# A change to a kernel

A Trainium2 kernel in Tile for eight cores. Each change is traced through the code before it is run; then its result is given, and at the end why.

## The inputs

From the reference program:

~~~python
kernel_name = 'mk_prb_d1_jaxref_r8_84eb24'
~~~

The reference program's inputs, by name, type and shape, before any split over the cores:

~~~text
L0_attn_hidden_states: bfloat16 [2, 1024, 256]
L0_attn_basis_q: bfloat16 [64, 256]
L0_attn_phase_q: bfloat16 [256, 64]
L0_attn_amp_q: bfloat16 [256, 64]
L0_attn_basis_k: bfloat16 [64, 256]
L0_attn_phase_k: bfloat16 [256, 64]
L0_attn_amp_k: bfloat16 [256, 64]
L0_attn_basis_v: bfloat16 [64, 256]
L0_attn_phase_v: bfloat16 [256, 64]
L0_attn_amp_v: bfloat16 [256, 64]
L0_attn_basis_o: bfloat16 [64, 256]
L0_attn_phase_o: bfloat16 [256, 64]
L0_attn_amp_o: bfloat16 [256, 64]
L0_ffn_w_norm: bfloat16 [256]
L0_ffn_w_router: bfloat16 [256, 32]
L0_ffn_w_gate: bfloat16 [32, 256, 176]
L0_ffn_w_up: bfloat16 [32, 256, 176]
L0_ffn_w_down: bfloat16 [32, 176, 256]
L0_ffn_sw_gate: bfloat16 [256, 704]
L0_ffn_sw_up: bfloat16 [256, 704]
L0_ffn_sw_down: bfloat16 [704, 256]
L0_ffn_w_shared_gate: bfloat16 [256, 1]
~~~

## The kernel

This version passes the check below. Parts that the changes do not touch are left out, as marked.

~~~python
import numpy as np
import concourse.bass as bass
import concourse.tile as tile
from concourse import mybir
F32 = mybir.dt.float32
BF = mybir.dt.bfloat16
I32 = mybir.dt.int32
U32 = mybir.dt.uint32
ACT = mybir.ActivationFunctionType
ALU = mybir.AluOpType
AX = mybir.AxisListType
ET = mybir.EngineType
PSUM = bass.MemoryType.PSUM
DRAM = bass.MemoryType.DRAM
MAGIC = 12582912.0
H = 256
MAT = "qkvo"
def input_shard_spec():
    ep = ("core_a", "core_b", "hbm")
    return {
        "L0_ffn_w_gate": (ep, None, None),
        "L0_ffn_w_up": (ep, None, None),
        "L0_ffn_w_down": (ep, None, None),
    }
def _layout(parts):
    offs, n = {}, 0
    for name, w in parts:
        offs[name] = (n, w)
        n += w
    return offs, n
CB, NCB = _layout([("ident", 128), ("nident", 128), ("tris", 128), ("ones", 128), ("iota32", 32)])
CF, NCF = _layout([("iota16", 16), ("iota8", 8), ("tok", 16), ("mE", 32), ("mHi", 128), ("Esel", 4),
                   ("gE", 32), ("krow", 1), ("mhalf", 16), ("hm", 4)])
def _consts():
    p = np.arange(128)
    cb = np.zeros((128, NCB), np.float32)
    cf = np.zeros((128, NCF), np.float32)
    def put(a, lay, name, v):
        o, w = lay[name]
        a[:, o:o + w] = v
# ... lines 41 to 55 left out
    e = np.arange(32)
    put(cf, CF, "gE", (e // 4 * 512 + e % 4)[None, :])
    put(cf, CF, "krow", (p % 32 == 16).astype(np.float32)[:, None])
    put(cf, CF, "mhalf", -0.5)
    put(cf, CF, "hm", (p[:, None] // 32 == np.arange(4)[None, :]).astype(np.float32))
    return cb, cf
def kernel(tc, ins, outs):
    nc = tc.nc
    I = {k.replace("L0_ffn_", "").replace("L0_attn_", ""): v for k, v in ins.items()}
# ... lines 65 to 69 left out
    cf_d = nc.inline_tensor(cf_np, name="own_cf")
    groups = [list(range(8))]
    xflat = I["hidden_states"].rearrange("b s h -> (b s) h")
    with (
        tc.tile_pool(name="w", bufs=1) as wp,
        tc.tile_pool(name="d", bufs=1, space=DRAM) as dp,
        tc.tile_pool(name="psS", bufs=2, space=PSUM) as psS,
        tc.tile_pool(name="psT", bufs=2, space=PSUM) as psT,
        tc.tile_pool(name="psV", bufs=1, space=PSUM) as psV,
        tc.tile_pool(name="psM", bufs=1, space=PSUM) as psM,
        tc.tile_pool(name="work", bufs=2) as wk,
        tc.manual_schedule(engines={ET.PE, ET.DVE, ET.Activation}),
    ):
        def T(shape, dt, name):
            return wp.tile(shape, dt, name=name)
        xb = T([128, 4, 2, H], BF, "xb")
# ... lines 86 to 89 left out
        cf = T([128, NCF], F32, "cf")
# ... lines 91 to 95 left out
        wg = T([128, 4, 2, 176], BF, "wg")
        wu = T([128, 4, 2, 176], BF, "wu")
        wd = T([88, 4, 2, H], BF, "wd")
        def ld_ph(eng, i):
            eng.dma_start(out=ph[:, i], in_=I[f"phase_{MAT[i]}"].rearrange("(a p) h -> p a h", p=128))
        def ld_am(eng, i):
            eng.dma_start(out=am[:, i], in_=I[f"amp_{MAT[i]}"].rearrange("(a p) h -> p a h", p=128))
        def ld_bas(eng, i):
            eng.dma_start(out=bas[:, i], in_=I[f"basis_{MAT[i]}"][:, :])
        dmy = T([128, 1], F32, "dmy")
        nc.vector.memset(dmy[:], 0.0)
        ld_ph(nc.scalar, 1)
        ld_ph(nc.scalar, 0)
        nc.scalar.dma_start(out=cb[:], in_=cb_d[:, :])
        nc.scalar.dma_start(out=cf[:], in_=cf_d[:, :])
        nc.scalar.activation(out=dmy[:], in_=dmy[:], func=ACT.Sin)
        base = (pid // 4) * 1024
        for i in range(4):
            row = base + ((pid + i) % 4) * 256
            nc.sync.dma_start(
                out=xb[:, i], in_=xflat[bass.ds(row, 256), :].rearrange("(p j) h -> p j h", j=2))
        ld_am(nc.gpsimd, 1)
        ld_am(nc.gpsimd, 0)
        ld_bas(nc.sync, 1)
        ld_bas(nc.sync, 0)
        ld_ph(nc.gpsimd, 2)
        ld_ph(nc.gpsimd, 3)
        ld_am(nc.gpsimd, 2)
        ld_am(nc.gpsimd, 3)
        nc.sync.dma_start(out=wn[:], in_=I["w_norm"].rearrange("(a p) -> p a", p=128))
        nc.sync.dma_start(out=wr[:, :, 0:32], in_=I["w_router"].rearrange("(a p) e -> p a e", p=128))
        nc.sync.dma_start(out=wr[:, :, 32:33], in_=I["w_shared_gate"].rearrange("(a p) e -> p a e", p=128))
        ld_bas(nc.sync, 2)
        ld_bas(nc.sync, 3)
        nc.sync.dma_start(out=swg[:], in_=I["sw_gate"].rearrange("(a p) f -> p a f", p=128))
        nc.sync.dma_start(out=swu[:], in_=I["sw_up"].rearrange("(a p) f -> p a f", p=128))
        nc.sync.dma_start(out=swd[:, 0:5], in_=I["sw_down"][0:640].rearrange("(a p) h -> p a h", p=128))
        nc.sync.dma_start(out=swd[:64, 5], in_=I["sw_down"][640:704])
        for e in range(4):
            nc.sync.dma_start(out=wg[:, e], in_=I["w_gate"][e].rearrange("(a p) f -> p a f", p=128))
            nc.sync.dma_start(out=wu[:, e], in_=I["w_up"][e].rearrange("(a p) f -> p a f", p=128))
        for e in range(4):
            nc.sync.dma_start(out=wd[:, e], in_=I["w_down"][e].rearrange("(f p) h -> p f h", p=88))
        def C(name, n=128):
            lay, t = (CB, cb) if name in CB else (CF, cf)
            o, w = lay[name]
            return t[:n, o:o + w]
        def pM(name):
            return psM.tile([128, 512], F32, tag="M", name=name)
        def pT(name):
            return psT.tile([128, 512], F32, tag="T", name=name)
        def pS(name):
            return psS.tile([128, 1024], F32, tag="S", name=name)
        wt = T([64, 2, 16, 32], BF, "wt")
        Va = T([128, 8, 16, 17], BF, "Va")
        Mz = T([128, 2, 4, 128], BF, "Mz")
        nc.gpsimd.memset(wt[:], 0.0)
        nc.gpsimd.memset(Mz[:], 0.0)
        nc.gpsimd.memset(Va[:, :, :, 16:17], 1.0)
        y = T([128, 512], F32, "y")
        kk = T([128, 512], F32, "kk")
        sn = T([128, 512], F32, "sn")
        W = T([128, 4, 2, 64], BF, "W")
        def cos_a(i2):
            c = slice(i2 * 256, i2 * 256 + 256)
            src = ph[:, 2 * i2:2 * i2 + 2].rearrange("p a b c -> p (a b c)")
            nc.vector.tensor_scalar(out=y[:, c], in0=src, scalar1=float(1 / (2 * np.pi)), scalar2=0.25,
                                    op0=ALU.mult, op1=ALU.add)
            nc.vector.tensor_scalar(out=kk[:, c], in0=y[:, c], scalar1=MAGIC, scalar2=-MAGIC, op0=ALU.add, op1=ALU.add)
            nc.vector.tensor_tensor(out=y[:, c], in0=y[:, c], in1=kk[:, c], op=ALU.subtract)
            nc.scalar.activation(out=sn[:, c], in_=y[:, c], func=ACT.Sin, scale=6.283185)
        def cos_b(i2):
            c = slice(i2 * 256, i2 * 256 + 256)
            nc.vector.tensor_tensor(out=W[:, 2 * i2:2 * i2 + 2].rearrange("p a b c -> p (a b c)"), in0=sn[:, c],
                                    in1=am[:, 2 * i2:2 * i2 + 2].rearrange("p a b c -> p (a b c)"), op=ALU.mult)
        st = T([128, 8, 6], F32, "st")
        mv = T([128, 8, 2], F32, "mv")
        va = T([128, 8], F32, "va")
        rstd = T([128, 8], F32, "rstd")
        def powmh(o, i_, n):
            nc.gpsimd.tensor_tensor(out=o, in0=i_, in1=C("mhalf")[:, 0:n], op=ALU.pow)
        def xstats(i):
            for t in (2 * i, 2 * i + 1):
                nc.vector.bn_stats(out=st[:, t], in_=xb[:, t // 2, t % 2])
                nc.vector.bn_aggr(out=mv[:, t], in_=st[:, t])
            c = slice(2 * i, 2 * i + 2)
            nc.gpsimd.tensor_scalar(out=va[:, c], in0=mv[:, c, 1], scalar1=1e-5, scalar2=None, op0=ALU.add)
            powmh(rstd[:, c], va[:, c], 2)
        xn = T([128, 8, H], BF, "xn")
        xnT = T([128, 2, 1024], BF, "xnT")
        def xnorm(i):
            for t in (2 * i, 2 * i + 1):
                nc.vector.tensor_scalar(out=xn[:, t], in0=xb[:, t // 2, t % 2], scalar1=mv[:, t, 0:1],
                                        scalar2=rstd[:, t:t + 1], op0=ALU.subtract, op1=ALU.mult)
        def xtr(i, eng):
            ps = pT("psx")
            psb = ps[:, 0:256].bitcast(BF).rearrange("p (a t q) -> p a t q", a=2, t=2)
            for a in range(2):
                for t in range(2):
                    nc.tensor.transpose(psb[:, a, t], xn[:, 2 * i + t, a * 128:(a + 1) * 128], C("ident"))
            o = xnT[:, :, i * 256:(i + 1) * 256].rearrange("p a (t q) -> p a t q", t=2)
            if eng == "v":
                nc.vector.tensor_copy(out=o, in_=psb)
            else:
                nc.scalar.copy(o, psb)
        def combined_scale(mvv, rs, n, nm):
            a = T([128, n], F32, "ca" + nm)
            s = T([128, n], F32, "cs" + nm)
            nc.gpsimd.tensor_tensor(out=a[:], in0=rs, in1=rs, op=ALU.mult)
            nc.gpsimd.tensor_tensor(out=a[:], in0=a[:], in1=mvv, op=ALU.mult)
            nc.gpsimd.tensor_scalar(out=a[:], in0=a[:], scalar1=1e-6, scalar2=None, op0=ALU.add)
            powmh(a[:], a[:], n)
            nc.gpsimd.tensor_tensor(out=s[:], in0=a[:], in1=rs, op=ALU.mult)
            return s
        MTg = T([128, 4, 2, 2, 128], BF, "MTg")
        MTvo = T([128, 2, 2, H], BF, "MTvo")
        wt2 = T([64, 2, H], BF, "wt2")
        def w_tr(i2):
            ps = pM("psw")
            psb = ps[:64, 0:256].bitcast(BF)
            for m in range(2):
                for a in range(2):
                    nc.tensor.transpose(psb[:, m * 256 + a * 128:m * 256 + (a + 1) * 128], W[:, 2 * i2 + m, a], C("ident"))
            if i2 == 0:
                nc.scalar.copy(wt[:, :, :, 0:16], psb.rearrange("p (m h d) -> p m h d", m=2, d=16))
            else:
                nc.scalar.copy(wt2[:].rearrange("p m h -> p (m h)"), psb)
        def mt_g(g, ps):
            for m in range(2):
                for a in range(2):
                    c = (2 * m + a) * 128
                    nc.tensor.matmul(ps[:, c:c + 128], lhsT=bas[:, m, a * 128:(a + 1) * 128],
                                     rhs=wt[:, m, 4 * g:4 * g + 4].rearrange("p h d -> p (h d)"), start=True, stop=True)
            nc.scalar.copy(MTg[:, g].rearrange("p m a c -> p (m a c)"), ps[:, 0:512])
        def mt_vo(m, ps):
            for a in range(2):
                nc.tensor.matmul(ps[:, a * 256:(a + 1) * 256], lhsT=bas[:, 2 + m, a * 128:(a + 1) * 128],
                                 rhs=wt2[:, m], start=True, stop=True)
            nc.scalar.copy(MTvo[:, m].rearrange("p a c -> p (a c)"), ps[:, 0:512])
        KT = T([128, 4, 1024], BF, "KT")
        QTc = T([128, 4, 256], BF, "QTc")
        QTm = T([128, 4, 4, 256], BF, "QTm")
        QAc = T([128, 4, 256], BF, "QAc")
        QAm = T([128, 4, 4, 256], BF, "QAm")
        def kproj(g, hf, ps, eng):
            for a in range(2):
                nc.tensor.matmul(ps[:, 0:512], lhsT=MTg[:, g, 1, a], rhs=xnT[:, a, hf * 512:(hf + 1) * 512],
                                 start=(a == 0), stop=(a == 1))
            o = KT[:, g, hf * 512:(hf + 1) * 512]
            if eng == "v":
                nc.vector.tensor_scalar(out=o, in0=ps[:, 0:512], scalar1=C("krow"), scalar2=None, op0=ALU.add)
            else:
                nc.scalar.activation(out=o, in_=ps[:, 0:512], func=ACT.Identity, bias=C("krow"))
        def qproj(g, ps, eng):
            for a in range(2):
                nc.tensor.matmul(ps[:, 0:256], lhsT=MTg[:, g, 0, a], rhs=xnT[:, a, 0:256], start=(a == 0), stop=(a == 1))
            nc.scalar.mul(QTc[:, g], ps[:, 0:256], 0.25)
            for j in range(4):
                eng.tensor_scalar(out=QTm[:, g, j], in0=QTc[:, g], scalar1=C("hm")[:, j:j + 1], scalar2=None, op0=ALU.mult)
        def vproj(t2, ps):
            for t in range(2):
                kt = 2 * t2 + t
                for a in range(2):
                    nc.tensor.matmul(ps[:, t * 256:(t + 1) * 256], lhsT=xnT[:, a, kt * 128:(kt + 1) * 128],
                                     rhs=MTvo[:, 0, a], start=(a == 0), stop=(a == 1))
            nc.scalar.copy(Va[:, 2 * t2:2 * t2 + 2, :, 0:16], ps[:, 0:512].rearrange("p (t h d) -> p t h d", t=2, d=16))
        cos_a(0)
        xstats(0)
        cos_b(0)
        w_tr(0)
        xstats(1)
        xnorm(0)
        mt_g(0, pM("psm0"))
        xtr(0, "s")
        xstats(2)
        xnorm(1)
        xtr(1, "v")
        cos_a(1)
        qproj(0, pM("psq"), nc.vector)
        xstats(3)
        kproj(0, 0, pS("psk"), "s")
        xnorm(2)
        xtr(2, "s")
        cos_b(1)
        xnorm(3)
        xtr(3, "v")
        kproj(0, 1, pS("psk"), "s")
        nc.scalar.activation(out=dmy[:], in_=dmy[:], func=ACT.Exp)
        s_own = None
        xs = T([128, 2, H], BF, "xs")
        xT = T([128, 2, 256], BF, "xT")
        x2T = T([128, 2, 256], BF, "x2T")
# ... lines 288 to 299 left out
        amask = T([128, 8, 2, 32], BF, "amask")
        R = {}
        def rt_pool():
            R["s"] = combined_scale(mv[:, 0:2, 1], rstd[:, 0:2], 2, "o")
            nc.gpsimd.tensor_copy(out=wnf[:], in_=wn[:])
            for a in range(2):
                nc.gpsimd.tensor_scalar(out=wrf[:, a], in0=wr[:, a], scalar1=wnf[:, a:a + 1], scalar2=None, op0=ALU.mult)
            nc.gpsimd.tensor_copy(out=whl[:, 0], in_=wrf[:])
            nc.gpsimd.tensor_tensor(out=whl[:, 1], in0=wrf[:], in1=whl[:, 0], op=ALU.subtract)
            nc.gpsimd.tensor_scalar(out=nmean[:], in0=mv[:, 0:2, 0], scalar1=-1.0, scalar2=None, op0=ALU.mult)
        def rt_xT():
            ps = pM("psxT")
            psb = ps[:, 0:256].bitcast(BF).rearrange("p (a t q) -> p a t q", a=2, t=2)
            for a in range(2):
                for t in range(2):
                    nc.tensor.transpose(psb[:, a, t], xb[:, 0, t, a * 128:(a + 1) * 128], C("ident"))
            nc.scalar.copy(xT[:].rearrange("p a (t q) -> p a t q", t=2), psb)
        def rt_mm():
            ps = pM("psr")
            R["ps"] = ps
# ... lines 320 to 330 left out
                        k += 1
            nc.scalar.copy(csum[:], ps[:, 0:33])
        def rt_top():
            ps, s_own = R["ps"], R["s"]
            for j in range(2):
                nc.vector.scalar_tensor_tensor(out=lg[:, j], in0=csum[:], scalar=nmean[:, j:j + 1],
                                               in1=ps[:, 64 + j * 33:97 + j * 33], op0=ALU.mult, op1=ALU.add)
# ... lines 338 to 346 left out
        def rt_bcast():
            with tc.collective(replica_groups=groups, shared_outs=[amask[:]], sems=1) as cc:
                (recv,) = cc.sems
                inc = cc.remote_dma_broadcast_einops(amask[:], mk[:], remote_sem=recv, repeat="R p j e -> S p R j e")
                cc.wait_inc(recv, inc, acquire=[amask[:]])
        nm0 = T([128, 2], F32, "nm0")
        zs = T([128, 2], F32, "zs")
# ... lines 354 to 356 left out
        sg = T([128, 2], F32, "sg")
# ... lines 358 to 365 left out
        def rt_w2():
            nc.vector.reciprocal(out=rz[:], in_=zs[:])
            for j in range(2):
                nc.gpsimd.tensor_scalar(out=w4[:, j], in0=w4[:, j], scalar1=rz[:, j:j + 1], scalar2=0.5,
                                        op0=ALU.mult, op1=ALU.mult)
        def x2_a():
            for j in range(2):
                nc.vector.tensor_scalar(out=xs[:, j], in0=xb[:, 0, j], scalar1=mv[:, j, 0:1],
                                        scalar2=R["s"][:, j:j + 1], op0=ALU.subtract, op1=ALU.mult)
        def x2_b():
            ps = pM("psx2")
            psb = ps[:, 0:256].bitcast(BF).rearrange("p (a t q) -> p a t q", a=2, t=2)
            for a in range(2):
                for t in range(2):
                    nc.tensor.transpose(psb[:, a, t], xs[:, t, a * 128:(a + 1) * 128], C("ident"))
            for a in range(2):
                nc.scalar.activation(out=x2T[:, a].rearrange("p (t q) -> p t q", t=2), in_=psb[:, a],
                                     func=ACT.Copy, scale=wnf[:, a:a + 1])
# ... lines 384 to 387 left out
        A = T([128, 16, 4, 16], F32, "A")
        B = T([128, 16, 4, 8], F32, "B")
        idx = T([128, 4], I32, "idx")
        xg = T([128, 4, H], BF, "xg")
# ... lines 392 to 431 left out
        o3 = T([64, 16, 8], F32, "o3")
        def po_list():
            ps = pM("psi")
            R["psi"] = ps
            for c in range(16):
                nc.tensor.matmul(ps[:64, 0:32], lhsT=A[:, c].rearrange("p e h -> p (e h)"),
                                 rhs=B[:, c].rearrange("p e h -> p (e h)"), start=(c == 0), stop=(c == 15))
        def po_list2():
            ps = R["psi"]
            nc.vector.tensor_tensor(out=o1[:].rearrange("p e l -> p (e l)"), in0=ps[:64, 0:32], in1=C("mE", 64), op=ALU.mult)
# ... lines 442 to 444 left out
        def po_list3():
            ps = R["psi"]
            nc.tensor.matmul(ps[:, 64:68], lhsT=o3[:].rearrange("p a b -> p (a b)"), rhs=C("Esel", 64), start=True, stop=True)
            nc.vector.tensor_copy(out=idx[:], in_=ps[:, 64:68])
            for e in range(4):
                nc.gpsimd.indirect_dma_start(
                    out=xg[:, e], out_offset=None, in_=xflat,
                    in_offset=bass.IndirectOffsetOnAxis(ap=idx[:, e:e + 1], axis=0))
        Rw = T([128, 2, 32], F32, "Rw")
        R2 = T([128, 2, 32], F32, "R2")
# ... lines 455 to 457 left out
        rowi = T([128, 2, 4], I32, "rowi")
        def own_a():
            pos_own = pos[:].rearrange("p c j e -> p c (j e)")[:, bass.ds(pid_p, 1)]
            nc.gpsimd.tensor_scalar(out=Rw[:].rearrange("p j e -> p (j e)").unsqueeze(1), in0=pos_own, scalar1=127.5,
# ... lines 462 to 465 left out
            nc.gpsimd.tensor_tensor(out=Rw[:], in0=Rw[:], in1=C("gE").unsqueeze(1).to_broadcast([128, 2, 32]), op=ALU.add)
            for j in range(2):
                nc.gpsimd.tensor_tensor(out=eqR[:, j], in0=eq[:, j], in1=Rw[:, j].unsqueeze(1).to_broadcast([128, 4, 32]),
                                        op=ALU.mult)
        def own_b():
            nc.vector.tensor_reduce(out=rows[:], in_=eqR[:], axis=AX.X, op=ALU.add)
            nc.gpsimd.tensor_scalar(out=vld[:], in0=rows[:], scalar1=4095.5, scalar2=None, op0=ALU.is_lt)
# ... lines 473 to 475 left out
        dg = T([128, 2, 4, 128], BF, "dg")
        def own_c():
            for j in range(2):
                for kq in range(4):
                    nc.gpsimd.tensor_scalar(out=dg[:, j, kq], in0=C("ident"), scalar1=w4[:, j, kq:kq + 1], scalar2=None,
                                            op0=ALU.mult)
        stg = T([128, 4, 6], F32, "stg")
        mvg = T([128, 4, 2], F32, "mvg")
        vg = T([128, 4], F32, "vg")
        rg = T([128, 4], F32, "rg")
        xgs = T([128, 4, H], BF, "xgs")
        xgT = T([128, 2, 4, 128], BF, "xgT")
        hT = T([88, 4, 2, 128], BF, "hT")
        Y = T([128, 4, H], BF, "Y")
        th = T([88, 4, 256], F32, "th")
        def ff_st():
            for e in range(4):
                nc.vector.bn_stats(out=stg[:, e], in_=xg[:, e])
                nc.vector.bn_aggr(out=mvg[:, e], in_=stg[:, e])
            nc.gpsimd.tensor_scalar(out=vg[:], in0=mvg[:, :, 1], scalar1=1e-5, scalar2=None, op0=ALU.add)
            powmh(rg[:], vg[:], 4)
            R["sg"] = combined_scale(mvg[:, :, 1], rg[:], 4, "g")
        def ff_x():
            for e in range(4):
                nc.vector.tensor_scalar(out=xgs[:, e], in0=xg[:, e], scalar1=mvg[:, e, 0:1], scalar2=R["sg"][:, e:e + 1],
                                        op0=ALU.subtract, op1=ALU.mult)
        def ff_tr(a):
            ps = pM("psg")
            psb = ps[:, 0:256].bitcast(BF).rearrange("p (e q) -> p e q", e=4)
            for e in range(4):
                nc.tensor.transpose(psb[:, e], xgs[:, e, a * 128:(a + 1) * 128], C("ident"))
            nc.scalar.activation(out=xgT[:, a], in_=psb, func=ACT.Copy, scale=wnf[:, a:a + 1])
        def ff_up(e):
            ps = pM("pse")
            R["pse"] = ps
            psq = ps[:].rearrange("p (u f q) -> p u f q", u=2, f=2)
            for u, wt_ in enumerate((wg, wu)):
                for f in range(2):
                    for a in range(2):
                        nc.tensor.matmul(psq[:88, u, f], lhsT=wt_[:, e, a, f * 88:f * 88 + 88], rhs=xgT[:, a, e],
                                         start=(a == 0), stop=(a == 1))
            nc.scalar.activation(out=th[:, e], in_=ps[:88, 0:256], func=ACT.Tanh, scale=0.5)
        def ff_act(e):
            ps = R["pse"]
            nc.vector.scalar_tensor_tensor(out=th[:, e], in0=th[:, e], scalar=1.0, in1=ps[:88, 0:256],
                                           op0=ALU.add, op1=ALU.mult)
            nc.vector.tensor_tensor(out=hT[:, e].rearrange("p f q -> p (f q)"), in0=th[:, e], in1=ps[:88, 256:512],
                                    op=ALU.mult)
        def ff_dn(e2):
            ps = pM("psy")
            for ee in range(2):
                e = e2 * 2 + ee
                for f in range(2):
                    nc.tensor.matmul(ps[:, ee * 256:(ee + 1) * 256], lhsT=hT[:, e, f], rhs=wd[:, e, f],
                                     start=(f == 0), stop=(f == 1))
            nc.scalar.copy(Y[:, 2 * e2:2 * e2 + 2].rearrange("p e h -> p (e h)"), ps[:])
        ytab = dp.tile([8, 128, 1024], BF, name="ytab")
# ... lines 533 to 548 left out
        def sh_up(f):
            fn = 128 if f < 5 else 64
            ps = pM("pssh")
            R["pssh"] = ps
            for u, wt_ in enumerate((swg, swu)):
                for a in range(2):
                    nc.tensor.matmul(ps[:fn, u * 256:(u + 1) * 256], lhsT=wt_[:, a, f * 128:f * 128 + fn], rhs=x2T[:, a],
                                     start=(a == 0), stop=(a == 1))
            tt = wk.tile([128, 256], F32, tag="tt", name="tt")
            R["tt"] = tt
            nc.scalar.activation(out=tt[:fn], in_=ps[:fn, 0:256], func=ACT.Tanh, scale=0.5)
        def sh_act(f):
            fn = 128 if f < 5 else 64
            ps, tt = R["pssh"], R["tt"]
            nc.vector.scalar_tensor_tensor(out=tt[:fn], in0=tt[:fn], scalar=1.0, in1=ps[:fn, 0:256],
                                           op0=ALU.add, op1=ALU.mult)
            nc.vector.tensor_tensor(out=hs_[:fn, f], in0=tt[:fn], in1=ps[:fn, 256:512], op=ALU.mult)
        def sh_dn():
# ... lines 567 to 569 left out
            for j in range(2):
                for f in range(6):
                    fn = 128 if f < 5 else 64
                    nc.tensor.matmul(ps[:, j * 256:(j + 1) * 256], lhsT=hs_[:fn, f, j * 128:(j + 1) * 128],
                                     rhs=swd[:fn, f], start=(f == 0), stop=(f == 5))
        def sh_acc():
            ps = R["psd"]
            for j in range(2):
                nc.vector.scalar_tensor_tensor(out=acc[:, j], in0=ps[:, j * 256:(j + 1) * 256], scalar=sg[:, j:j + 1],
                                               in1=xx[:, j], op0=ALU.mult, op1=ALU.add)
        attn = T([128, 2, H], BF, "attn")
        rd = T([128, 2, 16], F32, "rd")
        aT = T([128, 2, 256], BF, "aT")
        PTs, PVs = {}, {}
        def a_S(h, qt):
            g, j = divmod(h, 4)
            ps = pS("pss")
            for hf in range(2):
                nc.tensor.matmul(ps[:, hf * 512:(hf + 1) * 512], lhsT=QTm[:, g, j, qt * 128:(qt + 1) * 128],
                                 rhs=KT[:, g, hf * 512:(hf + 1) * 512], start=True, stop=True)
            nc.vector.tensor_reduce(out=Mz[:, qt, g, 32 * j + 16:32 * j + 17], in_=ps[:], axis=AX.X, op=ALU.max)
        def a_QA(g):
            ps = pM("psqa")
            nc.tensor.matmul(ps[:, 0:256], lhsT=C("ident"), rhs=QTc[:, g], start=True, stop=False)
            for qt in range(2):
                nc.tensor.matmul(ps[:, qt * 128:(qt + 1) * 128], lhsT=Mz[:, qt, g], rhs=C("nident"), start=False,
                                 stop=(qt == 1))
            nc.scalar.copy(QAc[:, g], ps[:, 0:256])
            for j in range(4):
                nc.vector.tensor_scalar(out=QAm[:, g, j], in0=QAc[:, g], scalar1=C("hm")[:, j:j + 1], scalar2=None,
                                        op0=ALU.mult)
        def a_T(h, half):
            g, j = divmod(h, 4)
            if half == 0:
                PTs[h] = wk.tile([128, 8, 256], BF, tag="PT", name="PT", bufs=3)
            PT = PTs[h]
            for t2 in (2 * half, 2 * half + 1):
                ps = pT("pst")
                for t in range(2):
                    kt = 2 * t2 + t
                    nc.tensor.matmul(ps[:, t * 256:(t + 1) * 256], lhsT=KT[:, g, kt * 128:(kt + 1) * 128],
                                     rhs=QAm[:, g, j], start=True, stop=True)
                nc.scalar.activation(out=PT[:, 2 * t2:2 * t2 + 2].rearrange("p t q -> p (t q)"), in_=ps[:], func=ACT.Exp)
        def a_PV(h, qt):
            if h % 8 == 0 and qt == 0:
                PVs[0] = psV.tile([128, 8, 2, 17], F32, tag="V", name="pv")
            pv, PT = PVs[0], PTs[h]
            for kt in range(8):
                nc.tensor.matmul(pv[:, h % 8, qt], lhsT=PT[:, kt, qt * 128:(qt + 1) * 128], rhs=Va[:, kt, h],
                                 start=(kt == 0), stop=(kt == 7))
            if h % 8 == 7 and qt == 1:
                b = h // 8
                nc.vector.reciprocal(out=rd[:, :, b * 8:(b + 1) * 8], in_=pv[:, :, :, 16].rearrange("p h q -> p q h"))
                for q in range(2):
                    nc.vector.tensor_tensor(
                        out=attn[:, q, b * 128:(b + 1) * 128].rearrange("p (h d) -> p h d", d=16),
                        in0=pv[:, :, q, 0:16],
                        in1=rd[:, q, b * 8:(b + 1) * 8].unsqueeze(2).to_broadcast([128, 8, 16]), op=ALU.mult)
        def a_tr(b):
            ps = pM("psat")
            psb = ps[:, 0:128].bitcast(BF)
            for t in range(2):
                nc.tensor.transpose(psb[:, t * 128:(t + 1) * 128], attn[:, t, b * 128:(b + 1) * 128], C("ident"))
            nc.scalar.copy(aT[:, b], psb)
        fill = {}
        def at(hs, *fns):
            fill.setdefault(hs, []).extend(fns)
        NH = 16
        LT = 11
        LV = 14
        at(0, rt_pool, rt_xT)
        at(1, rt_mm)
        at(2, rt_top, rt_bcast)
        at(3, rt_w, lambda: w_tr(1))
        at(4, lambda: mt_g(1, pT("psm")), lambda: mt_vo(0, pT("psm")), rt_w2)
        at(5, lambda: kproj(1, 0, pT("psk"), "s"), lambda: qproj(1, pT("psq"), nc.gpsimd))
        at(6, lambda: kproj(1, 1, pT("psk"), "s"), lambda: vproj(0, pT("psv")))
        at(7, lambda: vproj(1, pT("psv")), lambda: vproj(2, pT("psv")))
        at(8, lambda: vproj(3, pT("psv")), lambda: mt_g(2, pT("psm")))
        at(9, lambda: a_QA(0))
        at(10, lambda: kproj(2, 0, pT("psk"), "s"), lambda: qproj(2, pT("psq"), nc.gpsimd))
        at(11, lambda: kproj(2, 1, pM("psk"), "s"))
        at(12, po_mm, po_pool)
        at(13, po_AB)
        at(14, po_list)
        at(15, po_list2)
        at(16, po_list3, own_a)
        at(17, lambda: a_QA(1))
        at(18, lambda: mt_g(3, pM("psm")))
        at(19, lambda: kproj(3, 0, pM("psk"), "s"))
        at(20, lambda: kproj(3, 1, pM("psk"), "s"))
        at(21, lambda: qproj(3, pM("psq"), nc.gpsimd), ff_st)
        at(22, ff_x, x2_a)
        at(23, lambda: ff_tr(0))
        at(24, lambda: ff_tr(1))
        at(25, lambda: a_QA(2), own_b)
        at(26, lambda: ff_up(0))
        at(27, lambda: ff_act(0), lambda: ff_up(1))
        at(28, lambda: ff_act(1), lambda: ff_up(2))
        at(29, lambda: ff_act(2), lambda: ff_up(3))
        at(30, lambda: ff_act(3))
        at(31, lambda: ff_dn(0))
        at(32, lambda: ff_dn(1), ff_bcast)
        at(33, lambda: a_QA(3), own_c)
        at(34, x2_b, lambda: mt_vo(1, pM("psm")))
        for f in range(6):
            at(35 + f, lambda f=f: sh_up(f))
            at(36 + f, lambda f=f: sh_act(f))
        at(42, sh_dn)
        at(43, sh_acc, lambda: a_tr(0))
        for hs in range(2 * NH + LV):
            s, half = divmod(hs, 2)
            if s < NH:
                a_S(s, half)
            if 0 <= hs - LT < 2 * NH:
                a_T(*divmod(hs - LT, 2))
            if 0 <= hs - LV < 2 * NH:
                a_PV(*divmod(hs - LV, 2))
            for fn in fill.get(hs, []):
# ... lines 689 to 691 left out
        ps = pS("psf")
# ... lines 693 to 702 left out
        with tc.collective(replica_groups=groups, shared_outs=[every[:]], sems=1) as cc:
# ... lines 704 to 706 left out
        of = out[:, :, :].rearrange("b (c p j) h -> p (b c) (j h)", p=128, j=2)
# ... lines 708 to 711 left out
~~~

## The check

Each version is built for the chip and then run in the instruction-level simulator with its race detector on. The run must end, and the outputs must be finite and agree with the reference within bounds. A version can fail by a data race, a semaphore race, a deadlock, NaN or inf, wrong values, a read of memory that it has not written, or a refusal by the build. The simulator fills memory that was never written with NaN and refuses most reads of bytes that still belong to an earlier tile. Tile gives a tile its slot at its first write; tiles of one tag take their slots in the order in which the code first writes them, while other ready work may be reordered; a deadlock over slots is found when the kernel is built.

## Change 1, to the kernel above

~~~diff
--- before.py
+++ after.py
@@ -30,7 +30,7 @@
     return offs, n
 CB, NCB = _layout([("ident", 128), ("nident", 128), ("tris", 128), ("ones", 128), ("iota32", 32)])
 CF, NCF = _layout([("iota16", 16), ("iota8", 8), ("tok", 16), ("mE", 32), ("mHi", 128), ("Esel", 4),
-                   ("gE", 32), ("krow", 1), ("mhalf", 16), ("hm", 4)])
+                   ("gE", 32), ("krow", 1), ("hm", 2)])
 def _consts():
     p = np.arange(128)
     cb = np.zeros((128, NCB), np.float32)
@@ -56,8 +56,7 @@
     e = np.arange(32)
     put(cf, CF, "gE", (e // 4 * 512 + e % 4)[None, :])
     put(cf, CF, "krow", (p % 32 == 16).astype(np.float32)[:, None])
-    put(cf, CF, "mhalf", -0.5)
-    put(cf, CF, "hm", (p[:, None] // 32 == np.arange(4)[None, :]).astype(np.float32))
+    put(cf, CF, "hm", 0.25 * (p[:, None] // 32 % 2 == np.arange(2)[None, :]))
     return cb, cf
 def kernel(tc, ins, outs):
     nc = tc.nc
@@ -78,7 +77,7 @@
         tc.tile_pool(name="psV", bufs=1, space=PSUM) as psV,
         tc.tile_pool(name="psM", bufs=1, space=PSUM) as psM,
         tc.tile_pool(name="work", bufs=2) as wk,
-        tc.manual_schedule(engines={ET.PE, ET.DVE, ET.Activation}),
+        tc.manual_schedule(engines={ET.PE, ET.DVE, ET.Activation, ET.Pool}),
     ):
         def T(shape, dt, name):
             return wp.tile(shape, dt, name=name)
@@ -103,39 +102,46 @@
         def ld_bas(eng, i):
             eng.dma_start(out=bas[:, i], in_=I[f"basis_{MAT[i]}"][:, :])
         dmy = T([128, 1], F32, "dmy")
+        wt = T([64, 2, 16, 32], BF, "wt")
+        Va = T([128, 8, 16, 17], BF, "Va")
+        Mz = T([128, 2, 4, 2, 128], BF, "Mz")
         nc.vector.memset(dmy[:], 0.0)
+        nc.vector.memset(wt[:], 0.0)
+        nc.vector.memset(Va[:, :, :, 16:17], 1.0)
+        nc.vector.memset(Mz[:], 0.0)
         ld_ph(nc.scalar, 1)
         ld_ph(nc.scalar, 0)
         nc.scalar.dma_start(out=cb[:], in_=cb_d[:, :])
-        nc.scalar.dma_start(out=cf[:], in_=cf_d[:, :])
+        ld_am(nc.scalar, 1)
+        ld_am(nc.scalar, 0)
         nc.scalar.activation(out=dmy[:], in_=dmy[:], func=ACT.Sin)
         base = (pid // 4) * 1024
         for i in range(4):
             row = base + ((pid + i) % 4) * 256
             nc.sync.dma_start(
                 out=xb[:, i], in_=xflat[bass.ds(row, 256), :].rearrange("(p j) h -> p j h", j=2))
-        ld_am(nc.gpsimd, 1)
-        ld_am(nc.gpsimd, 0)
-        ld_bas(nc.sync, 1)
-        ld_bas(nc.sync, 0)
-        ld_ph(nc.gpsimd, 2)
-        ld_ph(nc.gpsimd, 3)
-        ld_am(nc.gpsimd, 2)
-        ld_am(nc.gpsimd, 3)
+            if i == 0:
+                ld_bas(nc.sync, 1)
+            if i == 1:
+                ld_bas(nc.sync, 0)
+        nc.gpsimd.dma_start(out=cf[:], in_=cf_d[:, :])
+        ld_ph(nc.sync, 2)
+        ld_ph(nc.sync, 3)
         nc.sync.dma_start(out=wn[:], in_=I["w_norm"].rearrange("(a p) -> p a", p=128))
         nc.sync.dma_start(out=wr[:, :, 0:32], in_=I["w_router"].rearrange("(a p) e -> p a e", p=128))
         nc.sync.dma_start(out=wr[:, :, 32:33], in_=I["w_shared_gate"].rearrange("(a p) e -> p a e", p=128))
+        ld_am(nc.sync, 2)
+        ld_am(nc.sync, 3)
         ld_bas(nc.sync, 2)
         ld_bas(nc.sync, 3)
+        for e in range(4):
+            nc.sync.dma_start(out=wg[:, e], in_=I["w_gate"][e].rearrange("(a p) f -> p a f", p=128))
+            nc.sync.dma_start(out=wu[:, e], in_=I["w_up"][e].rearrange("(a p) f -> p a f", p=128))
+            nc.sync.dma_start(out=wd[:, e], in_=I["w_down"][e].rearrange("(f p) h -> p f h", p=88))
         nc.sync.dma_start(out=swg[:], in_=I["sw_gate"].rearrange("(a p) f -> p a f", p=128))
         nc.sync.dma_start(out=swu[:], in_=I["sw_up"].rearrange("(a p) f -> p a f", p=128))
         nc.sync.dma_start(out=swd[:, 0:5], in_=I["sw_down"][0:640].rearrange("(a p) h -> p a h", p=128))
         nc.sync.dma_start(out=swd[:64, 5], in_=I["sw_down"][640:704])
-        for e in range(4):
-            nc.sync.dma_start(out=wg[:, e], in_=I["w_gate"][e].rearrange("(a p) f -> p a f", p=128))
-            nc.sync.dma_start(out=wu[:, e], in_=I["w_up"][e].rearrange("(a p) f -> p a f", p=128))
-        for e in range(4):
-            nc.sync.dma_start(out=wd[:, e], in_=I["w_down"][e].rearrange("(f p) h -> p f h", p=88))
         def C(name, n=128):
             lay, t = (CB, cb) if name in CB else (CF, cf)
             o, w = lay[name]
@@ -146,12 +152,6 @@
             return psT.tile([128, 512], F32, tag="T", name=name)
         def pS(name):
             return psS.tile([128, 1024], F32, tag="S", name=name)
-        wt = T([64, 2, 16, 32], BF, "wt")
-        Va = T([128, 8, 16, 17], BF, "Va")
-        Mz = T([128, 2, 4, 128], BF, "Mz")
-        nc.gpsimd.memset(wt[:], 0.0)
-        nc.gpsimd.memset(Mz[:], 0.0)
-        nc.gpsimd.memset(Va[:, :, :, 16:17], 1.0)
         y = T([128, 512], F32, "y")
         kk = T([128, 512], F32, "kk")
         sn = T([128, 512], F32, "sn")
@@ -170,23 +170,34 @@
                                     in1=am[:, 2 * i2:2 * i2 + 2].rearrange("p a b c -> p (a b c)"), op=ALU.mult)
         st = T([128, 8, 6], F32, "st")
         mv = T([128, 8, 2], F32, "mv")
-        va = T([128, 8], F32, "va")
         rstd = T([128, 8], F32, "rstd")
-        def powmh(o, i_, n):
-            nc.gpsimd.tensor_tensor(out=o, in0=i_, in1=C("mhalf")[:, 0:n], op=ALU.pow)
+        s_own = T([128, 2], F32, "s_own")
+        nmr = T([128, 8], F32, "nmr")
         def xstats(i):
             for t in (2 * i, 2 * i + 1):
                 nc.vector.bn_stats(out=st[:, t], in_=xb[:, t // 2, t % 2])
+            for t in (2 * i, 2 * i + 1):
                 nc.vector.bn_aggr(out=mv[:, t], in_=st[:, t])
-            c = slice(2 * i, 2 * i + 2)
-            nc.gpsimd.tensor_scalar(out=va[:, c], in0=mv[:, c, 1], scalar1=1e-5, scalar2=None, op0=ALU.add)
-            powmh(rstd[:, c], va[:, c], 2)
+        def xrstd(i0, i1):
+            c = slice(2 * i0, 2 * i1)
+            nc.gpsimd.tensor_scalar(out=rstd[:, c], in0=mv[:, c, 1], scalar1=1e-5, scalar2=-0.5, op0=ALU.add, op1=ALU.pow)
+        def x2scale():
+            nc.gpsimd.tensor_scalar(out=s_own[:], in0=mv[:, 0:2, 1], scalar1=1.0 + 1e-6, scalar2=1e-11,
+                                    op0=ALU.mult, op1=ALU.add)
+            nc.gpsimd.tensor_scalar(out=s_own[:], in0=s_own[:], scalar1=0.0, scalar2=-0.5, op0=ALU.add, op1=ALU.pow)
         xn = T([128, 8, H], BF, "xn")
         xnT = T([128, 2, 1024], BF, "xnT")
         def xnorm(i):
             for t in (2 * i, 2 * i + 1):
                 nc.vector.tensor_scalar(out=xn[:, t], in0=xb[:, t // 2, t % 2], scalar1=mv[:, t, 0:1],
                                         scalar2=rstd[:, t:t + 1], op0=ALU.subtract, op1=ALU.mult)
+        def xnorm_act(i):
+            c = slice(2 * i, 2 * i + 2)
+            nc.vector.scalar_tensor_tensor(out=nmr[:, c], in0=mv[:, c, 0], scalar=-1.0, in1=rstd[:, c],
+                                           op0=ALU.mult, op1=ALU.mult)
+            for t in (2 * i, 2 * i + 1):
+                nc.scalar.activation(out=xn[:, t], in_=xb[:, t // 2, t % 2], func=ACT.Identity,
+                                     scale=rstd[:, t:t + 1], bias=nmr[:, t:t + 1])
         def xtr(i, eng):
             ps = pT("psx")
             psb = ps[:, 0:256].bitcast(BF).rearrange("p (a t q) -> p a t q", a=2, t=2)
@@ -198,15 +209,6 @@
                 nc.vector.tensor_copy(out=o, in_=psb)
             else:
                 nc.scalar.copy(o, psb)
-        def combined_scale(mvv, rs, n, nm):
-            a = T([128, n], F32, "ca" + nm)
-            s = T([128, n], F32, "cs" + nm)
-            nc.gpsimd.tensor_tensor(out=a[:], in0=rs, in1=rs, op=ALU.mult)
-            nc.gpsimd.tensor_tensor(out=a[:], in0=a[:], in1=mvv, op=ALU.mult)
-            nc.gpsimd.tensor_scalar(out=a[:], in0=a[:], scalar1=1e-6, scalar2=None, op0=ALU.add)
-            powmh(a[:], a[:], n)
-            nc.gpsimd.tensor_tensor(out=s[:], in0=a[:], in1=rs, op=ALU.mult)
-            return s
         MTg = T([128, 4, 2, 2, 128], BF, "MTg")
         MTvo = T([128, 2, 2, H], BF, "MTvo")
         wt2 = T([64, 2, H], BF, "wt2")
@@ -233,10 +235,8 @@
                                  rhs=wt2[:, m], start=True, stop=True)
             nc.scalar.copy(MTvo[:, m].rearrange("p a c -> p (a c)"), ps[:, 0:512])
         KT = T([128, 4, 1024], BF, "KT")
-        QTc = T([128, 4, 256], BF, "QTc")
-        QTm = T([128, 4, 4, 256], BF, "QTm")
-        QAc = T([128, 4, 256], BF, "QAc")
-        QAm = T([128, 4, 4, 256], BF, "QAm")
+        QTm = T([128, 4, 2, 256], BF, "QTm")
+        QAm = T([128, 4, 2, 256], BF, "QAm")
         def kproj(g, hf, ps, eng):
             for a in range(2):
                 nc.tensor.matmul(ps[:, 0:512], lhsT=MTg[:, g, 1, a], rhs=xnT[:, a, hf * 512:(hf + 1) * 512],
@@ -246,12 +246,11 @@
                 nc.vector.tensor_scalar(out=o, in0=ps[:, 0:512], scalar1=C("krow"), scalar2=None, op0=ALU.add)
             else:
                 nc.scalar.activation(out=o, in_=ps[:, 0:512], func=ACT.Identity, bias=C("krow"))
-        def qproj(g, ps, eng):
+        def qproj(g, ps):
             for a in range(2):
                 nc.tensor.matmul(ps[:, 0:256], lhsT=MTg[:, g, 0, a], rhs=xnT[:, a, 0:256], start=(a == 0), stop=(a == 1))
-            nc.scalar.mul(QTc[:, g], ps[:, 0:256], 0.25)
-            for j in range(4):
-                eng.tensor_scalar(out=QTm[:, g, j], in0=QTc[:, g], scalar1=C("hm")[:, j:j + 1], scalar2=None, op0=ALU.mult)
+            for sl in range(2):
+                nc.scalar.activation(out=QTm[:, g, sl], in_=ps[:, 0:256], func=ACT.Copy, scale=C("hm")[:, sl:sl + 1])
         def vproj(t2, ps):
             for t in range(2):
                 kt = 2 * t2 + t
@@ -264,24 +263,26 @@
         cos_b(0)
         w_tr(0)
         xstats(1)
+        xrstd(0, 2)
+        mt_g(0, pM("psm0"))
+        xstats(2)
         xnorm(0)
-        mt_g(0, pM("psm0"))
         xtr(0, "s")
-        xstats(2)
-        xnorm(1)
+        xnorm_act(1)
+        xstats(3)
+        xrstd(2, 4)
+        x2scale()
+        cos_a(1)
         xtr(1, "v")
-        cos_a(1)
-        qproj(0, pM("psq"), nc.vector)
-        xstats(3)
+        qproj(0, pM("psq"))
         kproj(0, 0, pS("psk"), "s")
         xnorm(2)
-        xtr(2, "s")
+        xnorm_act(3)
+        xtr(2, "v")
         cos_b(1)
-        xnorm(3)
         xtr(3, "v")
-        kproj(0, 1, pS("psk"), "s")
+        kproj(0, 1, pS("psk"), "v")
         nc.scalar.activation(out=dmy[:], in_=dmy[:], func=ACT.Exp)
-        s_own = None
         xs = T([128, 2, H], BF, "xs")
         xT = T([128, 2, 256], BF, "xT")
         x2T = T([128, 2, 256], BF, "x2T")
@@ -300,7 +301,6 @@
         amask = T([128, 8, 2, 32], BF, "amask")
         R = {}
         def rt_pool():
-            R["s"] = combined_scale(mv[:, 0:2, 1], rstd[:, 0:2], 2, "o")
             nc.gpsimd.tensor_copy(out=wnf[:], in_=wn[:])
             for a in range(2):
                 nc.gpsimd.tensor_scalar(out=wrf[:, a], in0=wr[:, a], scalar1=wnf[:, a:a + 1], scalar2=None, op0=ALU.mult)
@@ -331,7 +331,7 @@
                         k += 1
             nc.scalar.copy(csum[:], ps[:, 0:33])
         def rt_top():
-            ps, s_own = R["ps"], R["s"]
+            ps = R["ps"]
             for j in range(2):
                 nc.vector.scalar_tensor_tensor(out=lg[:, j], in0=csum[:], scalar=nmean[:, j:j + 1],
                                                in1=ps[:, 64 + j * 33:97 + j * 33], op0=ALU.mult, op1=ALU.add)
@@ -371,7 +371,14 @@
         def x2_a():
             for j in range(2):
                 nc.vector.tensor_scalar(out=xs[:, j], in0=xb[:, 0, j], scalar1=mv[:, j, 0:1],
-                                        scalar2=R["s"][:, j:j + 1], op0=ALU.subtract, op1=ALU.mult)
+                                        scalar2=s_own[:, j:j + 1], op0=ALU.subtract, op1=ALU.mult)
+        xtab = dp.tile([8, 128, 512], BF, name="xtab")
+        def x2_bcast():
+            with tc.collective(replica_groups=groups, shared_outs=[xtab[:]], sems=1) as cc:
+                (recv,) = cc.sems
+                inc = cc.remote_dma_broadcast_einops(xtab[:], xs[:].rearrange("p j h -> p (j h)"), remote_sem=recv,
+                                                     repeat="R p f -> S R p f")
+                cc.wait_inc(recv, inc, acquire=[xtab[:]])
         def x2_b():
             ps = pM("psx2")
             psb = ps[:, 0:256].bitcast(BF).rearrange("p (a t q) -> p a t q", a=2, t=2)
@@ -448,7 +455,7 @@
             nc.vector.tensor_copy(out=idx[:], in_=ps[:, 64:68])
             for e in range(4):
                 nc.gpsimd.indirect_dma_start(
-                    out=xg[:, e], out_offset=None, in_=xflat,
+                    out=xg[:, e], out_offset=None, in_=xtab[:].rearrange("c p (j h) -> (c p j) h", j=2),
                     in_offset=bass.IndirectOffsetOnAxis(ap=idx[:, e:e + 1], axis=0))
         Rw = T([128, 2, 32], F32, "Rw")
         R2 = T([128, 2, 32], F32, "R2")
@@ -479,31 +486,15 @@
                 for kq in range(4):
                     nc.gpsimd.tensor_scalar(out=dg[:, j, kq], in0=C("ident"), scalar1=w4[:, j, kq:kq + 1], scalar2=None,
                                             op0=ALU.mult)
-        stg = T([128, 4, 6], F32, "stg")
-        mvg = T([128, 4, 2], F32, "mvg")
-        vg = T([128, 4], F32, "vg")
-        rg = T([128, 4], F32, "rg")
-        xgs = T([128, 4, H], BF, "xgs")
         xgT = T([128, 2, 4, 128], BF, "xgT")
         hT = T([88, 4, 2, 128], BF, "hT")
         Y = T([128, 4, H], BF, "Y")
         th = T([88, 4, 256], F32, "th")
-        def ff_st():
-            for e in range(4):
-                nc.vector.bn_stats(out=stg[:, e], in_=xg[:, e])
-                nc.vector.bn_aggr(out=mvg[:, e], in_=stg[:, e])
-            nc.gpsimd.tensor_scalar(out=vg[:], in0=mvg[:, :, 1], scalar1=1e-5, scalar2=None, op0=ALU.add)
-            powmh(rg[:], vg[:], 4)
-            R["sg"] = combined_scale(mvg[:, :, 1], rg[:], 4, "g")
-        def ff_x():
-            for e in range(4):
-                nc.vector.tensor_scalar(out=xgs[:, e], in0=xg[:, e], scalar1=mvg[:, e, 0:1], scalar2=R["sg"][:, e:e + 1],
-                                        op0=ALU.subtract, op1=ALU.mult)
         def ff_tr(a):
             ps = pM("psg")
             psb = ps[:, 0:256].bitcast(BF).rearrange("p (e q) -> p e q", e=4)
             for e in range(4):
-                nc.tensor.transpose(psb[:, e], xgs[:, e, a * 128:(a + 1) * 128], C("ident"))
+                nc.tensor.transpose(psb[:, e], xg[:, e, a * 128:(a + 1) * 128], C("ident"))
             nc.scalar.activation(out=xgT[:, a], in_=psb, func=ACT.Copy, scale=wnf[:, a:a + 1])
         def ff_up(e):
             ps = pM("pse")
@@ -581,43 +572,51 @@
         rd = T([128, 2, 16], F32, "rd")
         aT = T([128, 2, 256], BF, "aT")
         PTs, PVs = {}, {}
-        def a_S(h, qt):
-            g, j = divmod(h, 4)
+        def head(i):
+            g, r = divmod(i, 4)
+            sl, up = divmod(r, 2)
+            return g, sl, up, 4 * g + 2 * up + sl
+        def a_S(i, qt):
+            g, sl, up, h = head(i)
+            r = slice(64 * up, 64 * up + 64)
             ps = pS("pss")
             for hf in range(2):
-                nc.tensor.matmul(ps[:, hf * 512:(hf + 1) * 512], lhsT=QTm[:, g, j, qt * 128:(qt + 1) * 128],
-                                 rhs=KT[:, g, hf * 512:(hf + 1) * 512], start=True, stop=True)
-            nc.vector.tensor_reduce(out=Mz[:, qt, g, 32 * j + 16:32 * j + 17], in_=ps[:], axis=AX.X, op=ALU.max)
-        def a_QA(g):
+                nc.tensor.matmul(ps[:, hf * 512:(hf + 1) * 512], lhsT=QTm[r, g, sl, qt * 128:(qt + 1) * 128],
+                                 rhs=KT[r, g, hf * 512:(hf + 1) * 512], start=True, stop=True)
+                yield
+            c = 64 * up + 32 * sl + 16
+            nc.vector.tensor_reduce(out=Mz[:, qt, g, sl, c:c + 1], in_=ps[:], axis=AX.X, op=ALU.max)
+        def a_QA(m):
+            g, sl = divmod(m, 2)
             ps = pM("psqa")
-            nc.tensor.matmul(ps[:, 0:256], lhsT=C("ident"), rhs=QTc[:, g], start=True, stop=False)
+            nc.tensor.matmul(ps[:, 0:256], lhsT=C("ident"), rhs=QTm[:, g, sl], start=True, stop=False)
             for qt in range(2):
-                nc.tensor.matmul(ps[:, qt * 128:(qt + 1) * 128], lhsT=Mz[:, qt, g], rhs=C("nident"), start=False,
+                nc.tensor.matmul(ps[:, qt * 128:(qt + 1) * 128], lhsT=Mz[:, qt, g, sl], rhs=C("nident"), start=False,
                                  stop=(qt == 1))
-            nc.scalar.copy(QAc[:, g], ps[:, 0:256])
-            for j in range(4):
-                nc.vector.tensor_scalar(out=QAm[:, g, j], in0=QAc[:, g], scalar1=C("hm")[:, j:j + 1], scalar2=None,
-                                        op0=ALU.mult)
-        def a_T(h, half):
-            g, j = divmod(h, 4)
+            nc.scalar.copy(QAm[:, g, sl], ps[:, 0:256])
+        def a_T(i, half):
+            g, sl, up, h = head(i)
+            r = slice(64 * up, 64 * up + 64)
             if half == 0:
-                PTs[h] = wk.tile([128, 8, 256], BF, tag="PT", name="PT", bufs=3)
-            PT = PTs[h]
+                PTs[i] = wk.tile([128, 8, 256], BF, tag="PT", name="PT", bufs=3)
+            PT = PTs[i]
             for t2 in (2 * half, 2 * half + 1):
                 ps = pT("pst")
                 for t in range(2):
                     kt = 2 * t2 + t
-                    nc.tensor.matmul(ps[:, t * 256:(t + 1) * 256], lhsT=KT[:, g, kt * 128:(kt + 1) * 128],
-                                     rhs=QAm[:, g, j], start=True, stop=True)
+                    nc.tensor.matmul(ps[:, t * 256:(t + 1) * 256], lhsT=KT[r, g, kt * 128:(kt + 1) * 128],
+                                     rhs=QAm[r, g, sl], start=True, stop=True)
                 nc.scalar.activation(out=PT[:, 2 * t2:2 * t2 + 2].rearrange("p t q -> p (t q)"), in_=ps[:], func=ACT.Exp)
-        def a_PV(h, qt):
-            if h % 8 == 0 and qt == 0:
+                yield
+        def a_PV(i, qt):
+            g, sl, up, h = head(i)
+            if i % 8 == 0 and qt == 0:
                 PVs[0] = psV.tile([128, 8, 2, 17], F32, tag="V", name="pv")
-            pv, PT = PVs[0], PTs[h]
+            pv, PT = PVs[0], PTs[i]
             for kt in range(8):
                 nc.tensor.matmul(pv[:, h % 8, qt], lhsT=PT[:, kt, qt * 128:(qt + 1) * 128], rhs=Va[:, kt, h],
                                  start=(kt == 0), stop=(kt == 7))
-            if h % 8 == 7 and qt == 1:
+            if i % 8 == 7 and qt == 1:
                 b = h // 8
                 nc.vector.reciprocal(out=rd[:, :, b * 8:(b + 1) * 8], in_=pv[:, :, :, 16].rearrange("p h q -> p q h"))
                 for q in range(2):
@@ -635,54 +634,55 @@
         def at(hs, *fns):
             fill.setdefault(hs, []).extend(fns)
         NH = 16
-        LT = 11
-        LV = 14
-        at(0, rt_pool, rt_xT)
-        at(1, rt_mm)
+        LT = 6
+        LV = 10
+        for m in range(8):
+            at(4 * m + 5, lambda m=m: a_QA(m))
+        at(0, rt_pool, rt_xT, x2_a)
+        at(1, rt_mm, x2_bcast)
         at(2, rt_top, rt_bcast)
         at(3, rt_w, lambda: w_tr(1))
         at(4, lambda: mt_g(1, pT("psm")), lambda: mt_vo(0, pT("psm")), rt_w2)
-        at(5, lambda: kproj(1, 0, pT("psk"), "s"), lambda: qproj(1, pT("psq"), nc.gpsimd))
-        at(6, lambda: kproj(1, 1, pT("psk"), "s"), lambda: vproj(0, pT("psv")))
-        at(7, lambda: vproj(1, pT("psv")), lambda: vproj(2, pT("psv")))
-        at(8, lambda: vproj(3, pT("psv")), lambda: mt_g(2, pT("psm")))
-        at(9, lambda: a_QA(0))
-        at(10, lambda: kproj(2, 0, pT("psk"), "s"), lambda: qproj(2, pT("psq"), nc.gpsimd))
-        at(11, lambda: kproj(2, 1, pM("psk"), "s"))
-        at(12, po_mm, po_pool)
-        at(13, po_AB)
-        at(14, po_list)
-        at(15, po_list2)
-        at(16, po_list3, own_a)
-        at(17, lambda: a_QA(1))
-        at(18, lambda: mt_g(3, pM("psm")))
-        at(19, lambda: kproj(3, 0, pM("psk"), "s"))
-        at(20, lambda: kproj(3, 1, pM("psk"), "s"))
-        at(21, lambda: qproj(3, pM("psq"), nc.gpsimd), ff_st)
-        at(22, ff_x, x2_a)
-        at(23, lambda: ff_tr(0))
-        at(24, lambda: ff_tr(1))
-        at(25, lambda: a_QA(2), own_b)
-        at(26, lambda: ff_up(0))
-        at(27, lambda: ff_act(0), lambda: ff_up(1))
-        at(28, lambda: ff_act(1), lambda: ff_up(2))
-        at(29, lambda: ff_act(2), lambda: ff_up(3))
-        at(30, lambda: ff_act(3))
-        at(31, lambda: ff_dn(0))
-        at(32, lambda: ff_dn(1), ff_bcast)
-        at(33, lambda: a_QA(3), own_c)
-        at(34, x2_b, lambda: mt_vo(1, pM("psm")))
+        at(5, lambda: kproj(1, 0, pM("psk"), "s"))
+        at(6, lambda: kproj(1, 1, pM("psk"), "s"))
+        at(7, lambda: qproj(1, pM("psq")), lambda: vproj(0, pM("psv")))
+        at(8, lambda: vproj(1, pM("psv")), lambda: vproj(2, pM("psv")))
+        at(9, lambda: vproj(3, pM("psv")))
+        at(10, lambda: mt_g(2, pM("psm")), po_mm, po_pool)
+        at(11, lambda: kproj(2, 0, pM("psk"), "s"))
+        at(12, lambda: kproj(2, 1, pM("psk"), "s"), po_AB)
+        at(13, lambda: qproj(2, pM("psq")), po_list)
+        at(14, po_list2)
+        at(15, po_list3, own_a)
+        at(16, lambda: mt_g(3, pM("psm")))
+        at(17, lambda: kproj(3, 0, pM("psk"), "s"))
+        at(18, lambda: kproj(3, 1, pM("psk"), "s"), own_b)
+        at(19, lambda: qproj(3, pM("psq")), own_c)
+        at(20, lambda: ff_tr(0))
+        at(21, lambda: ff_tr(1))
+        at(22, lambda: ff_up(0))
+        at(23, lambda: ff_act(0), lambda: ff_up(1))
+        at(24, lambda: ff_act(1), lambda: ff_up(2))
+        at(25, lambda: ff_act(2))
+        at(26, lambda: ff_up(3))
+        at(27, lambda: ff_act(3), lambda: ff_dn(0))
+        at(28, lambda: ff_dn(1), ff_bcast)
+        at(30, x2_b, lambda: mt_vo(1, pM("psm")))
         for f in range(6):
-            at(35 + f, lambda f=f: sh_up(f))
-            at(36 + f, lambda f=f: sh_act(f))
-        at(42, sh_dn)
-        at(43, sh_acc, lambda: a_tr(0))
+            at(31 + f, lambda f=f: sh_up(f))
+            at(32 + f, lambda f=f: sh_act(f))
+        at(38, sh_dn)
+        at(39, sh_acc, lambda: a_tr(0))
         for hs in range(2 * NH + LV):
             s, half = divmod(hs, 2)
+            gs = []
             if s < NH:
-                a_S(s, half)
+                gs.append(a_S(s, half))
             if 0 <= hs - LT < 2 * NH:
-                a_T(*divmod(hs - LT, 2))
+                gs.append(a_T(*divmod(hs - LT, 2)))
+            for _ in range(3):
+                for x in gs:
+                    next(x, None)
             if 0 <= hs - LV < 2 * NH:
                 a_PV(*divmod(hs - LV, 2))
             for fn in fill.get(hs, []):
~~~

### Trace

1. Inventory, in diff order.
 - `hm` becomes [128,2] with 0.25 folded in, and `mhalf` goes.
 - Pool joins `manual_schedule`.
 - `wt`, `Va` and `Mz` move up, with their memsets on DVE; `Mz` gains an `sl` axis. The loads are re-queued.
 - `powmh`, `va` and `combined_scale` go; `xrstd`, `x2scale`, `s_own`, `nmr` and `xnorm_act` arrive.
 - `QTc` and `QAc` go; `QTm` and `QAm` shrink to two slots per group. The prologue is reordered.
 - `x2_bcast` fills the DRAM tile `xtab`, the gather reads `xtab`, and `ff_st`, `ff_x` and `xgs` go.
 - Heads are renumbered, with 64-row operands. `a_S` and `a_T` become generators. LT=6, LV=10, and most entries of `fill` are new.

2. Constants and loads. `_layout` recomputes NCF, and `put` for `hm` writes a (128,2) array into a width of 2. `cf` is F32 to F32, legal on the Pool queue. `ld_ph` already ran on scalar. `ld_am` leaves Pool for scalar and sync. The Trainium skill's DMA page ties a casting DMA to GpSimd, so the question is whether `am` differs in dtype from `amp_*`. The declaration of `am` is left out, so this stays a small open risk.

3. Statistics. `xstats(0)` and `xstats(1)` write mv[:,0:4], and `xrstd(0, 2)` reads c=0:4. `xstats(2)` and `xstats(3)` precede `xrstd(2, 4)`, c=4:8. The old scale was rstd·(var·rstd²+1e-6)^-0.5, which equals (var+1e-6(var+1e-5))^-0.5 = (var(1+1e-6)+1e-11)^-0.5. `x2scale` computes exactly that. `xnorm_act` gives x·rstd − mean·rstd; its bias `nmr` is written by DVE just before. The algebra closes.

4. Names. `rt_top` no longer assigns `s_own`, so it closes over the new tile, written by `x2scale` in the prologue. Printed uses of `R["s"]`, `R["sg"]`, `powmh` and `QTc` are all replaced. rt_w and other left-out bodies cannot be searched.

5. Prologue order. `xtr(0)` follows `xnorm(0)`. `xtr(1)` follows `xnorm_act(1)`. `kproj(0, 0)` needs blocks 0 and 1, both transposed by then. `kproj(0, 1)` follows `xtr(2)` and `xtr(3)`. DVE memsets of `wt` precede `w_tr(0)`'s copy. Nothing is read before it is written.

6. Head arithmetic. i=0 gives sl=0, up=0, h=0. i=1 gives up=1, h=2. i=2 gives sl=1, h=1. i=3 gives h=3. i=7 gives h=7 and i=15 gives h=15. Slot sl keeps rows with p//32%2==sl, so rows 64up..64up+63 hold only strip 2up+sl, which is head h. The max goes to column 64up+32sl+16, which is that strip's row 16, where `KT` holds 1 from `krow`. `a_QA` adds QTm[:, g, sl] and −Mzᵀ; the other strips' row 16 stays zero from the memset of `Mz`. Exponents are therefore q·k − max as before.

7. Generators. `a_S`: the first `next` takes the tile and issues hf=0, the second hf=1, the third the reduction. `a_T`: two chunks, then the end. `for _ in range(3)` drains both, so the reduction is not lost.

8. Trips. `a_QA(m)` needs heads 2m and 2m+1, whose last `a_S` is at hs=4m+3; it runs at 4m+5. `a_T(2m,0)` runs at 4m+6. PV(i) runs at 2i+10 and 2i+11, after a_T's last at 2i+7. PT has three slots: a_T(i+3) first writes at 2i+12, after PV(i,1) at 2i+11. Group 1 scores start at hs=8 after `qproj(1)` at 7; group 2 at 16 after 13; group 3 at 24 after 19. `Va` is complete at 9, before the first PV at 10. The loop ends at hs=41 and the last fill is 39.

9. Row tiles. `a_S` of head i interleaves with `a_T` of head i−3, so the two use opposite row halves. The skill's PSUM page warns that writes from different row tiles into one bank collide. Can that occur? `pS` and `pT` are separate pools (4 banks and 2), with psV and psM one each, 8 in all. Inside one tile every matmul shares one row half. A slot changes half only after its reader (the DVE reduction or the ACT Exp) has finished, and that reader needed the earlier matmuls. Closed by `ps = pT("pst")` versus `ps = pS("pss")`. Start partitions 0 and 64 are legal tile positions.

10. psM has one slot. Fill lists put `a_QA` first. At hs=25 the list is a_QA(5), ff_act(2), while `pse` from ff_up(2) at 24 is still to be read by ff_act(2). Is that a cycle? PE waits at a_QA(5) for the release. DVE's earlier work at 25 is a_S(12,1)'s reduction and the i=7 normalisation; their matmuls were issued before a_QA(5). ff_act(2) needs only `th`, from ACT at 24. ACT's `QAm` copy waits for PE, but DVE does not wait for that copy. The release is reached.

11. The same shape occurs at hs=33: a_QA(7), sh_act(1), sh_up(2). `pssh(1)` is read by sh_act(1), needing tanh from 32; DVE ahead of it holds nothing that depends on a_QA(7). `R["pssh"]` is still the f=1 tile, since sh_up(2) comes after. This stalls, with no cycle, provided orders are fixed per engine. `psi` is taken at 13 after a_QA(2) and qproj(2), and released at 15, with no other psM user at 14. ff_up(3) at 26 follows ff_act(2) at 25.

12. po_mm moved ahead of kproj(2, ·), with po_AB at 12. Both bodies are left out; `own_a` shows `pos` read on Pool, which cannot reach PSUM, so `pos` is in SBUF. Whether po_AB also reads PSUM is not settled.

13. Pool in program order: xrstd, x2scale, rt_pool, then later work including the four gathers, own_a, own_b and own_c. Cross-core: the only data that `x2_bcast` sends is xs, produced by x2_a at hs=0 from `s_own`, on every core before any later collective. No core must pass its arrival wait in `x2_bcast` for a peer to send its xs.

14. Gather. Core c's row is c·256+2p+j by the load `"(p j) h -> p j h"` and base+((pid+0)%4)·256. The view `(c p j) h` of `xtab` numbers rows identically, 2048 rows as in xflat. Values are (x−mean)·s_own in bf16, which is what `xgs` held. `cc.wait_inc(recv, inc, acquire=[xtab[:]])` orders all eight blocks before the read at hs=15. xs is never rewritten.

15. PV: the bank takes groups one after another, each closed at kt=7, so a later start clearing bits harms nothing. pv's second tile starts at hs=26, after the readers at 25. i%8==7 is the last head of each eight, b=h//8 giving 0 and 1.

16. Weighing: no certain fault appears. The riskiest new access is the gather from `xtab`, closed by the `acquire=[xtab[:]]` wait and matching row numbers; next come the psM inversions at 25 and 33, closed by ff_act and sh_act having no dependence on the waiting matmul. Left-out declarations and bodies keep some doubt. The forecast is a pass.

Verdict before the run: it passes the check (chance of passing: 74 in 100).

### Result

The version was refused by the build.

~~~text
AssertionError: tensor_scalar on nc.gpsimd: op0=add and op1=pow must each be one of bypass, add, subtract, mult, max, min, is_equal, is_gt, is_ge, is_le, is_lt, the Pool engine's TENSOR_SCALAR op set (neuron-cc: NCC_IXCG966 "Instruction engine check failed (Pool)"; a bit-vector op pair is a Vector-engine-only form there, NCC_IBIR766). not_equal and the bit-vector ops run on nc.vector.tensor_scalar; divide, pow, mod and abs_max on neither engine's tensor_scalar
~~~

## Trying a fix

The message refuses a `tensor_scalar` on `nc.gpsimd` with op0=add and op1=pow, because pow is outside the Pool engine's list for that instruction. The first such call reached is in `xrstd`, run as `xrstd(0, 2)`. The second line of `x2scale` carries the same pair and would be refused next. Change 1 set this off by folding the power into `tensor_scalar` and deleting `powmh` with its `mhalf` constant. Step 3 checked only the algebra. The passing version raised to -0.5 with a Pool `tensor_tensor` against `mhalf`, so a repair can supply that operand again. The exponent is needed at most 4 columns wide, for `rstd`. Moving the power to `nc.vector.tensor_scalar` would not help: the message excludes pow there too. The mult and add pair of `x2scale` is allowed and stays.

~~~diff
--- before.py
+++ after.py
@@ -31,5 +31,5 @@
 CB, NCB = _layout([("ident", 128), ("nident", 128), ("tris", 128), ("ones", 128), ("iota32", 32)])
 CF, NCF = _layout([("iota16", 16), ("iota8", 8), ("tok", 16), ("mE", 32), ("mHi", 128), ("Esel", 4),
-                   ("gE", 32), ("krow", 1), ("hm", 2)])
+                   ("gE", 32), ("krow", 1), ("mhalf", 4), ("hm", 2)])
 def _consts():
     p = np.arange(128)
@@ -57,4 +57,5 @@
     put(cf, CF, "gE", (e // 4 * 512 + e % 4)[None, :])
     put(cf, CF, "krow", (p % 32 == 16).astype(np.float32)[:, None])
+    put(cf, CF, "mhalf", -0.5)
     put(cf, CF, "hm", 0.25 * (p[:, None] // 32 % 2 == np.arange(2)[None, :]))
     return cb, cf
@@ -181,9 +182,10 @@
         def xrstd(i0, i1):
             c = slice(2 * i0, 2 * i1)
-            nc.gpsimd.tensor_scalar(out=rstd[:, c], in0=mv[:, c, 1], scalar1=1e-5, scalar2=-0.5, op0=ALU.add, op1=ALU.pow)
+            nc.gpsimd.tensor_scalar(out=rstd[:, c], in0=mv[:, c, 1], scalar1=1e-5, scalar2=None, op0=ALU.add)
+            nc.gpsimd.tensor_tensor(out=rstd[:, c], in0=rstd[:, c], in1=C("mhalf"), op=ALU.pow)
         def x2scale():
             nc.gpsimd.tensor_scalar(out=s_own[:], in0=mv[:, 0:2, 1], scalar1=1.0 + 1e-6, scalar2=1e-11,
                                     op0=ALU.mult, op1=ALU.add)
-            nc.gpsimd.tensor_scalar(out=s_own[:], in0=s_own[:], scalar1=0.0, scalar2=-0.5, op0=ALU.add, op1=ALU.pow)
+            nc.gpsimd.tensor_tensor(out=s_own[:], in0=s_own[:], in1=C("mhalf")[:, 0:2], op=ALU.pow)
         xn = T([128, 8, H], BF, "xn")
         xnT = T([128, 2, 1024], BF, "xnT")
~~~

Both powers now use the instruction form that the passing kernel used, also in place, with widths 4 and 2 matching `rstd[:, c]` and `s_own`. `cf` grows by four columns, and its load precedes the Pool work. The values are unchanged. The refusal came early in the build, so a later fault may still show: the psM slot order around `a_QA(5)` and `a_QA(7)`, the left-out po bodies, or the new collective. A pass is more likely than not. Chance of passing: 66 in 100.

The patched version passed the check.

The run confirms that the check takes the two-operand Pool power in both places; it was not run on a chip. The patch cures the fault and adds no order beyond the data. It gives up the fused add and power in `xrstd` and the removal of `mhalf`. No other printed line uses `ALU.pow`. The cause says step 3 "checked only the algebra"; step 3 also counted columns, as in "c=0:4".

## Why change 1 failed

The deciding rule is the build's: an op is judged together with its instruction and its engine. The Pool set for `tensor_scalar` has no `pow`, and the same op in a Pool `tensor_tensor` is accepted. Before the change, `powmh` kept every printed power in that second form, reading its exponent from `mhalf`, and each addition before it stood alone in a `tensor_scalar`.

On a chip. The build refuses this version, so no program exists and nothing reaches a chip.

The trace in hindsight. Step 3 missed the fault. It covered `xrstd` and `x2scale` but closed on "The algebra closes" after checking column ranges and the formula. It never quoted `op1=ALU.pow` or asked whether that engine's `tensor_scalar` takes the op. Step 4 then treated the removal of `powmh` only as a name check.

The printed code gave the hint: `powmh` spent a constant field, `mhalf`, and a separate Pool instruction on the power, and in `xstats` it came right after a `tensor_scalar` add that had `scalar2=None` free. That made the op's legality the question to settle; the exact set is the checker's rule.

Step 16 is false in "no certain fault appears": the refusal was certain. It ranked the `xtab` gather and the psM order as riskiest. The patched version keeps both and passed. It also keeps the re-queued loads that step 2 doubted and the moved `po_mm` and `po_AB` of step 12. The counts of steps 6, 7, 8 and 15 hold on a recount. One sentence of step 6 is too wide: in a slot of `Mz` not every other strip's row 16 stays zero, since the strip in the other row half takes the maximum of its own head. That is harmless, because `a_T` reads only the 64 rows of its own half. In step 10, "ff_act(2) needs only `th`" leaves out `pse`, which it also reads; those matmuls were issued at 24 too, so the conclusion stands.

To carry over. When a change moves an op to another instruction or engine, as here from `tensor_tensor` with a constant tile into an immediate of `tensor_scalar`, check that each op is in that instruction's op set on that engine. For `tensor_scalar`, `pow` is in neither the Pool nor the DVE one.
